# A change to a kernel

A Trainium2 kernel in Tile for eight cores. Each change is traced through the code before it is run; then its result is given, and at the end why.

## The inputs

From the reference program:

~~~python
kernel_name = 'mk_adj_resnorm_d4_adj_r2_6e0825'
~~~

The reference program's inputs, by name, type and shape, before any split over the cores:

~~~text
x: bfloat16 [8, 1024, 64]
adj: bfloat16 [1024, 1024]
L0_gnn_H: bfloat16 [1024, 64]
L0_gnn_W: bfloat16 [64, 64]
L0_gnn_W_ind: bfloat16 [64, 64]
L0_gnn_a_node: bfloat16 [64]
L0_gnn_a_gn: bfloat16 [64]
L0_gnn_a_ge: bfloat16 [64]
L0_gnn_fcW: bfloat16 [64, 128]
L0_gnn_fcb: bfloat16 [128]
L0_gnn_av: bfloat16 [128]
L1_gnn_Wh: bfloat16 [8, 64, 128]
L1_gnn_bh: bfloat16 [8, 128]
L1_gnn_W_out: bfloat16 [1024, 64]
L1_gnn_b_out: bfloat16 [64]
L2_gnn_intervention_value: bfloat16 [1, 64]
L2_gnn_W1: bfloat16 [64, 128]
L2_gnn_b1: bfloat16 [64]
L2_gnn_W2: bfloat16 [64, 64]
L2_gnn_b2: bfloat16 [64]
L3_gnn_W: bfloat16 [64, 64]
L3_gnn_a: bfloat16 [128]
~~~

## The kernel

This version passes the check below. Parts that the changes do not touch are left out, as marked.

~~~python
import numpy as np
import ml_dtypes
import concourse.bass as bass
import concourse.tile as tile
from concourse import mybir
F32 = mybir.dt.float32
BF = mybir.dt.bfloat16
ACT = mybir.ActivationFunctionType
ALU = mybir.AluOpType
AX = mybir.AxisListType
_N_CORES = 8
_GROUPS = [list(range(8))]
_SLOTS = 12
_NEG = -1.0e30
def input_shard_spec():
    return {"x": (("core_a", "core_b", "hbm"), None, None)}
def _windows():
    w = (1.0 + np.arange(1024)) ** -0.5
    w = w / w.mean()
    p = np.clip(0.00390625 * w[:, None] * w[None, :], 0.0, 1.0)
    np.fill_diagonal(p, 1.0)
    pg = np.stack([1.0 - np.prod(1.0 - p[g * 64:(g + 1) * 64], axis=0) for g in range(16)])
# ... lines 23 to 34 left out
    off = np.concatenate([[0], np.cumsum(nb)]) * 128
    return ([int(v) for v in nb], [int(v) for v in nbg], lo.tolist(), wid.tolist(),
            [int(v) for v in top], [int(v) for v in off[:-1]], int(off[-1]))
_NB, _NBG, _LO, _WID, _TOP, _OFF, _SLT = _windows()
_WMAX = max(128, max(max(w) for w in _WID[:4]))
_OKN = 651
_ALL = 127.5
def _constants():
    idx = np.arange(128)
    tri = np.tile(np.triu(np.ones((64, 64), np.float32)), (2, 1))
# ... lines 45 to 49 left out
    iota = np.tile(np.arange(256, dtype=np.float32), (128, 1))
# ... lines 51 to 55 left out
    for k, v in parts.items():
        offs[k] = (n, n + v.shape[1])
        cols.append(v)
        n += v.shape[1]
    return np.ascontiguousarray(np.concatenate(cols, 1)), offs
def kernel(tc, ins, outs):
    _emit(tc, ins, outs, None)
def _emit(tc, ins, outs, dbg):
    nc = tc.nc
    V, S, G, T = nc.vector, nc.scalar, nc.gpsimd, nc.tensor
    def mm(out, lhsT, rhs, start=True, stop=True):
        return T.matmul(out, lhsT, rhs, start=start, stop=stop, skip_group_check=True)
    from contextlib import ExitStack
    with ExitStack() as ctx:
        cp = ctx.enter_context(tc.sbuf_pool(name="consts", bufs=1))
        wp = ctx.enter_context(tc.sbuf_pool(name="work", bufs=1))
        rp = ctx.enter_context(tc.sbuf_pool(name="rot", bufs=2))
        pp = ctx.enter_context(tc.psum_pool(name="psum", bufs=1))
        def pa(name):
            return pp.tile([128, 1024], F32, name=name, tag="A", bufs=2)
        def pb(shape, name, dt=F32):
            return pp.tile(shape, dt, name=name, tag="B", bufs=3)
        def pc_(shape, name, dt=F32):
            return pp.tile(shape, dt, name=name, tag="C", bufs=1)
        home = {}
        def sb(shape, name, dt=BF, tag=None, pool=wp):
            tag = tag or name
            return home.setdefault(tag, pool).tile(shape, dt, name=name, tag=tag)
        def cb(shape, name, dt=BF, tag=None):
            return sb(shape, name, dt, tag, cp)
        S.preload_act_table_set("exp_and_others")
        cnp, coff = _constants()
        cst_d = nc.inline_tensor(cnp.astype(ml_dtypes.bfloat16), name="kconst")
        cst = cb([128, cnp.shape[1]], "cst")
        def cc(k, p0=0, p1=128):
            a, b = coff[k]
            return cst[p0:p1, a:b]
        def load(shape, name, src, eng=None, dt=BF):
            t_ = cb(shape, name, dt)
            (eng or nc.sync).dma_start(out=t_[:], in_=src)
            return t_
        col = lambda k: ins[k][:].rearrange("(p o) -> p o", o=1)
        row = lambda k: ins[k][:].rearrange("(o f) -> o f", o=1).to_broadcast([128, 64])
# ... lines 99 to 122 left out
        lod = nc.inline_tensor(np.tile(np.concatenate([np.array(_LO, np.float32).T.reshape(-1),
# ... lines 124 to 130 left out
        adjT = cb([128, 8, 1024], "adjT")
        QQ = cb([128, 8, 2, 8, 64], "QQ")
        for mt in range(8):
            nc.sync.dma_start_transpose(out=adjT[:, mt, :], in_=ins["adj"][:, mt * 128:(mt + 1) * 128])
        rep_d = nc.inline_tensor(np.tile(np.eye(64), (1, 8)).astype(ml_dtypes.bfloat16), name="krep")
        for hf in range(2):
            r = slice(64 - hf * 64, 128 - hf * 64)
            nc.sync.dma_start(out=QQ[r, :, hf, :, :].rearrange("p t h j -> p t (h j)"),
                              in_=rep_d[:, :][:, None, :].to_broadcast([64, 8, 512]))
        bo = load([128, 64], "bo", row("L1_gnn_b_out"), nc.gpsimd)
        iv = load([64, 1], "iv", ins["L2_gnn_intervention_value"][0, :].rearrange("(p o) -> p o", o=1), nc.gpsimd)
        W1 = load([64, 128], "W1", ins["L2_gnn_W1"][:, :], nc.gpsimd)
        W2 = cb([64, 2, 64], "W2")
        nc.gpsimd.dma_start(out=W2[:, 0, :], in_=ins["L2_gnn_W2"][:, :])
        b1 = cb([128, 1], "b1")
        nc.gpsimd.dma_start(out=b1[0:64, :], in_=col("L2_gnn_b1"))
        nc.gpsimd.dma_start(out=b1[64:128, :], in_=col("L2_gnn_b1"))
        b2 = load([64, 1], "b2", col("L2_gnn_b2"), nc.gpsimd)
        b2B = load([128, 64], "b2B", row("L2_gnn_b2"), nc.gpsimd)
        W3 = load([64, 64], "W3", ins["L3_gnn_W"][:, :], nc.gpsimd)
        a3 = load([64, 2], "a3", ins["L3_gnn_a"][:].rearrange("(o p) -> p o", p=64), nc.gpsimd)
        ones = cb([128, 128], "ones")
        G.memset(ones[:], 1.0)
        okt = cb([128, _OKN], "okt")
        okn = [0]
        def okay(src, op, val, eng=None):
            sh = list(src.shape)
            n = int(np.prod(sh[1:]))
            o = okt[0:sh[0], okn[0]:okn[0] + n]
            if len(sh) == 3:
                o = o.rearrange("p (a b) -> p a b", a=sh[1])
            elif len(sh) == 4:
                o = o.rearrange("p (a b c) -> p a b c", a=sh[1], b=sh[2])
            (eng or G).tensor_scalar(o, src, val, None, op)
            okn[0] += n
        navc = cb([128, 1], "navc")
        V.tensor_scalar(navc[:], fca[:, 1:2], -1.0, None, ALU.mult)
        fcbf = cb([128, 1], "fcbf", F32)
        V.tensor_copy(fcbf[:], fca[:, 0:1])
        pidx4 = cb([128, 1], "pidx4", F32)
        V.tensor_scalar(pidx4[:], cc("pidx"), 4.0, None, ALU.add)
        eps = cb([128, 1], "eps", F32)
        V.memset(eps[:], 1e-5)
        def layernorm(pre, outs_, parts=2, ordered=False):
            n = 8 // parts
            for i in range(parts):
                c = slice(i * n, i * n + n)
                st = rp.tile([128, n, 6], F32, name="ln_st", tag="ln_st")
                ag = rp.tile([128, n, 2], F32, name="ln_ag", tag="ln_ag")
                for t in range(n):
                    V.bn_stats(st[:, t, :], pre[:, i * n + t, :])
                for t in range(n):
                    V.bn_aggr(ag[:, t, :], st[:, t, :])
                lnv = rp.tile([128, n], F32, name="ln_ln", tag="ln_ln")
                with tc.issue_after(rstd_i.ins) if ordered and i else ExitStack():
                    S.activation(lnv[:], ag[:, :, 1], ACT.Ln, bias=eps[:])
                rstd = rp.tile([128, n], F32, name="ln_rstd", tag="ln_rstd")
                rstd_i = S.activation(rstd[:], lnv[:], ACT.Exp, scale=-0.5)
                cent = rp.tile([128, n, 64], F32, name="ln_cent", tag="ln_cent")
                V.tensor_tensor(cent[:], pre[:, c, :], ag[:, :, 0:1].to_broadcast([128, n, 64]), ALU.subtract)
                for eng, o in outs_:
                    eng.tensor_tensor(o[:, c, :], cent[:], rstd[:, :, None].to_broadcast([128, n, 64]), ALU.mult)
        ps = pb([64, 1024], "ps_xT", BF)
        for t in range(8):
            T.transpose(ps[:, t * 128:(t + 1) * 128], xn[:, t, :], I128)
        xT = cb([64, 1024], "xT")
        S.activation(xT[:], ps[:], ACT.Copy)
        maskN = cb([128, 8, 2, 64], "maskN")
        V.tensor_scalar(maskN[:, :, 0, :], Hn[:], 0.0, None, ALU.is_gt)
        V.tensor_copy(maskN[:, :, 1, :], maskN[:, :, 0, :])
        ps = pb([128, 512], "ps_mT", BF)
        for t in range(8):
            T.transpose(ps[(t // 4) * 64:(t // 4) * 64 + 64, (t % 4) * 128:(t % 4) * 128 + 128], maskN[:, t, 0, :], I128)
        maskP = cb([128, 512], "maskP")
        V.tensor_copy(maskP[:], ps[:])
        ps = pb([64, 64], "ps_wt", BF)
        T.transpose(ps[:], Wx[:, 0:64], I64)
        WT = cb([64, 64], "WT")
        V.tensor_copy(WT[:], ps[:])
        ps = pb([64, 2], "ps_wa")
        mm(ps[:], WT[:], avec[:])
        V.tensor_copy(Wx[:, 64:66], ps[:])
        bg = tc.high_priority(-4000)
        bg.__enter__()
        pct = pc_([128, 8, 16], "ps_cnt")
        for t in range(8):
            for mt in range(8):
                mm(pct[:, mt, t * 2:t * 2 + 2], adjN[:, t, mt * 128:(mt + 1) * 128], cc("half"))
        mem = sb([128, 8, 16], "mem")
        V.tensor_scalar(mem[:], pct[:], 1.0, None, ALU.min)
        prk_ = pc_([128, 8, 16], "ps_rank")
        for mt in range(8):
            mm(prk_[:, mt, :], cc("triu"), mem[:, mt, :], start=mt == 0, stop=False)
        for mt in range(7):
            mm(prk_[:, mt + 1:8, :], ones[:], mem[:, mt:mt + 1, :].to_broadcast([128, 7 - mt, 16]), start=False)
        key = sb([128, 8, 16], "rkey", F32)
        V.tensor_tensor(key[:], prk_[:], mem[:], ALU.mult)
        V.tensor_tensor(key[:], key[:], lot[:, 0:128].rearrange("p (a g) -> p a g", g=16), ALU.subtract)
        kl = sb([128, 8, 8, 2], "kl")
        V.tensor_copy(kl[:].rearrange("p t m g -> p m t g"), key[:].rearrange("p m (t g) -> p m t g", g=2))
        iotaW = cb([128, _WMAX, 16], "iotaW")
        G.tensor_copy(iotaW[:], cc("iota")[:, 1:_WMAX + 1][:, :, None].to_broadcast([128, _WMAX, 16]))
        LN = cb([128, 2, _SLT], "LN")
        negc = cb([128, 1], "negc", F32)
        V.memset(negc[:], _NEG)
        for t in range(8):
            for hf in range(2):
# ... lines 238 to 242 left out
        def selectors(t):
            W = max(_WID[t])
            if t < 4:
# ... lines 246 to 250 left out
                Sel[t] = [[sel[:, 0:_WID[t][mt], 2 * mt + hf] for hf in range(2)] for mt in range(8)]
                return
            sel = cb([128, sum(_WID[t]), 2], f"sel{t}")
            sl = []
            o = 0
            for mt in range(8):
                W = _WID[t][mt]
# ... lines 258 to 276 left out
        we = sb([128, 8], "we", F32)
        S.activation(we[:].rearrange("p (a t) -> p a t", a=2), sl0[:], ACT.Exp)
        hN = cb([128, 8, 65], "hN")
        S.activation(hN[:].rearrange("p (a t) f -> p a t f", a=2)[:, :, :, 0:64], phv[:, :, :, 0:64], ACT.Copy)
# ... lines 281 to 290 left out
        for hf in range(2):
            r = slice(hf * 64, hf * 64 + 64)
            mm(pcum[r, :], tri[r, :], maskP[r, :])
        rden = sb([128, 1], "rden", F32)
# ... lines 295 to 298 left out
        ex = sb([128, 64], "ex", F32)
        S.activation(ex[:], aggn[:, 1, :], ACT.Exp)
        yN = cb([128, 8, 65], "yN")
        S.activation(yN[:, :, 0:64], psy[:], ACT.Copy)
        G.memset(yN[:, :, 64:65], 1.0)
        keyP = cb([128, 512], "keyP")
        V.tensor_tensor(keyP[:], pcum[:], maskP[:], ALU.mult)
        V.tensor_scalar(ex[:], ex[:], 1.0, -1.0, ALU.min, ALU.add)
        heN = sb([128, 64], "heN")
        V.tensor_tensor(heN[:], ex[:], aggn[:, 1, :], ALU.max)
# ... lines 309 to 320 left out
        t1 = sb([128, 128], "t1")
        S.activation(t1[:], pst[:], ACT.Tanh, bias=fcbf[:])
        OHs = cb([128, 4, 512], "OHs")
        for k in range(3):
# ... lines 325 to 327 left out
        wb = gw[:, 1:2]
        S.activation(wb, pse[:], ACT.Exp)
        pcn = pa("ps_cumN")
        pcnv = pcn[:].rearrange("p (a c) -> p a c", a=2)[:, :, 0:256].rearrange("p a (t e) -> p a t e", t=4)
        for t in range(8):
            r = slice((t // 4) * 64, (t // 4) * 64 + 64)
            mm(pcnv[:, t // 4, t % 4, :], maskP[r, (t % 4) * 128:(t % 4) * 128 + 128], tri[r, :])
        keyN = cb([128, 8, 66], "keyN")
        V.tensor_tensor(keyN[:, :, 0:64].rearrange("p (a t) e -> p a t e", a=2), pcnv,
                        maskN[:, :, 0, :].rearrange("p (a t) e -> p a t e", a=2), ALU.mult)
        rem = sb([128, 8], "rem")
        V.tensor_scalar(rem[:].rearrange("p (a t) -> p a t", a=2), pcnv[:, :, :, 63], 3.0, 0.0, ALU.subtract, ALU.max)
        pbs = pb([128, 8], "ps_base")
        mm(pbs[:], cc("tris"), rem[:])
# ... lines 342 to 371 left out
        bg.__enter__()
        g1, g2 = tc.issue_after(dve_gate.ins), tc.issue_after(pe_gate.ins)
        g1.__enter__()
        g2.__enter__()
# ... lines 376 to 383 left out
        V.tensor_tensor(W0[:], WhT[:, :, None, :].to_broadcast([128, 8, 2, 64]),
                        WhT[:, :, 63:64, None].to_broadcast([128, 8, 2, 64]), ALU.subtract)
        Wb = sb([128, 8, 2, 64], "Wb", BF, "G2")
        V.tensor_copy(Wb[:], W0[:])
# ... lines 388 to 401 left out
        B2 = cb([128, 8, 64], "B2")
        S.activation(B2[:], ps[:], ACT.Copy, scale=0.01)
        def gather(out, t, lhs, bk, swap=False):
            started = set()
            for mt in range(8):
                W = _WID[t][mt]
                for hf in range(2):
                    lo = _LO[2 * t + hf][mt]
                    x0, x1_ = max(lo, bk * 512), min(lo + W, bk * 512 + 512)
                    if x0 < x1_:
                        o = (64 - hf * 64) if swap else hf * 64
                        mm(out[o:o + 64, x0 - bk * 512:x1_ - bk * 512], lhs(mt, hf),
                           Sel[t][mt][hf][:, x0 - lo:x1_ - lo], start=hf not in started, stop=False)
                        started.add(hf)
        def neg(t):
            for bk in range((_NB[t] + 3) // 4):
                pn = pc_([128, 512], "ps_N")
                gather(pn, t, lambda mt, hf: adjT[:, mt, t * 128 + hf * 64:t * 128 + hf * 64 + 64], bk, True)
                for hf in range(2):
                    r = slice(64 - hf * 64, 128 - hf * 64)
                    n = min(_TOP[2 * t + hf] - bk * 512, 512)
                    o = _OFF[t] + bk * 512
                    if n > 0:
                        S.activation(LN[r, hf, o:o + n], pn[r, 0:n], ACT.Identity, scale=-_NEG, bias=negc[r, :])
        for t in (0, 1, 4, 5):
            neg(t)
# ... lines 428 to 433 left out
        for hf in range(2):
            r = slice(hf * 64, hf * 64 + 64)
            mm(plv[:, hf, :, 0:3], I128, hN[:, hf * 4:hf * 4 + 4, 64:65].to_broadcast([128, 4, 3]), stop=False)
            for t in range(4):
                mm(plv[:, hf, t, 3:4], OHn[:, :, hf * 4 + t], hN[:, hf * 4 + t, 64:65], start=False, stop=False)
        for t in range(4):
            for k in range(4):
                for hf in range(2):
                    r = slice(hf * 64, hf * 64 + 64)
                    mm(pgw[:, hf, t, k, :], OHs[r, k, t * 128:(t + 1) * 128], gw[r, :], start=False)
        betaf = sb([128, 8, 4], "betaf", F32)
        beta = sb([128, 8, 4], "beta")
        S.activation(betaf[:].rearrange("p (a t) k -> p a t k", a=2), plv, ACT.Tanh, scale=0.5)
        V.tensor_scalar(beta[:], betaf[:], 0.5, 0.5, ALU.mult, ALU.add)
        U = cb([128, 8, 65, 4], "U")
# ... lines 449 to 452 left out
        for t2 in range(4):
            pD = pa("ps_D")
            pDv = pD[:].rearrange("p (a b k f) -> p a b k f", a=2, b=2, k=4)
            for a in range(2):
                t = t2 * 2 + a
                r = slice((t // 4) * 64, (t // 4) * 64 + 64)
                mm(pDv[:, a, 0, 0:3, :], I128, hN[:, t:t + 1, 0:64].to_broadcast([128, 3, 64]), stop=False)
                mm(pDv[:, a, 0, 3, :], OHn[:, :, t], hN[:, t, 0:64], start=False, stop=False)
                for k in range(4):
                    mm(pDv[:, a, :, k, :], OHs[r, k, (t % 4) * 128:(t % 4) * 128 + 128],
                       aggn[r, :, :].rearrange("p a f -> p (a f)"), start=False)
            tq = slice(t2 * 2, t2 * 2 + 2)
            DA = rp.tile([128, 2, 2, 64, 4], BF, name="DA", tag="P", bufs=3)
            after = tc.issue_after(E_i[t2 - 2].ins) if t2 >= 2 else ExitStack()
            with after:
                S.activation(DA[:].rearrange("p a b f k -> p (a b) k f"), pDv.rearrange("p a b k f -> p (a b) k f"),
                             ACT.Copy)
            z = rp.tile([128, 2, 64, 4], BF, name="z", tag="z")
            V.tensor_tensor(z[:], DA[:, :, 0], beta[:, tq, None, :].to_broadcast([128, 2, 64, 4]), ALU.mult)
            V.tensor_tensor(z[:], z[:], DA[:, :, 1], ALU.add)
            E = rp.tile([128, 2, 64, 4], BF, name="E", tag="E")
# ... lines 474 to 538 left out
            pre = sb([128, 8, 64], "pre", F32, "pre")
            pre_gate = V.tensor_tensor(pre[:], pm[:], q0[:], ALU.add)
            return pre, pre_gate, q0_i
        pre, pre_gate, q0_i = pair_attention(pair, True)
# ... lines 543 to 555 left out
        def turn(a):
            for t in range(a * 4, a * 4 + 4):
                for hf in range(2):
                    r = slice(hf * 64, hf * 64 + 64)
                    g = T.transpose(ps[r, t, :], xa[r, t, :], eye[r, hf * 64:hf * 64 + 64])
            V.tensor_copy(xaX[:, a * 4:a * 4 + 4, :], ps[:, a * 4:a * 4 + 4, :])
            return g
        def query(t):
            pq = pb([128, 8, 64], "ps_q")
            for h in range(8):
                for hf in range(2):
                    r = slice(hf * 64, hf * 64 + 64)
                    mm(pq[r, h, :], A2[r, h, :], xaX[r, t, :], start=h == 0, stop=False)
            prod = rp.tile([128, 8, 64], BF, name="prod", tag="prod")
            V.tensor_tensor(prod[:], pq[:], xaX[:, t:t + 1, :].to_broadcast([128, 8, 64]), ALU.mult)
            g = mm(pq[:].rearrange("p h j -> p (h j)"), cc("cneg"), prod[:].rearrange("p h j -> p (h j)"), start=False)
            S.activation(QQ[0:64, t, 0, :, :], pq[0:64, :, :], ACT.Copy)
            V.tensor_copy(QQ[64:128, t, 1, :, :], pq[64:128, :, :])
            return g
        Vs = cb([128, _SLT // 128, 2, 64], "Vs")
        def keys(t):
            keys_x(t)
            keys_v(t)
        def keys_x(t):
            for bk in range((_NB[t] + 3) // 4):
                px = pc_([128, 512], "ps_x")
                gather(px, t, lambda mt, hf: xa[:, mt, :], bk)
                for hf in range(2):
                    r = slice(hf * 64, hf * 64 + 64)
                    n = min(_TOP[2 * t + hf] - bk * 512, 512)
                    o = _OFF[t] + bk * 512
                    if n > 0:
                        V.tensor_copy(LN[r, hf, o:o + n], px[r, 0:n])
        def keys_v(t):
            lst = [(b, hf) for b in range(_NB[t]) for hf in range(2) if b < _NBG[2 * t + hf]]
            for c in range(0, len(lst), 8):
                part = lst[c:c + 8]
                pv = pb([128, 8, 64], "ps_V")
                for i, (b, hf) in enumerate(part):
                    mm(pv[:, i, :], LN[:, hf, _OFF[t] + b * 128:_OFF[t] + (b + 1) * 128], eye[:, hf * 64:hf * 64 + 64])
                o = (_OFF[t] // 128) * 2 + c
                g = V.tensor_copy(Vs[:].rearrange("p b a f -> p (b a) f")[:, o:o + len(part), :], pv[:, 0:len(part), :])
            return g
# ... lines 599 to 615 left out
        def scores(t, u):
            pS = pa("ps_S")
            for i, (hf, b) in enumerate(u):
                q = slice(_OFF[t] + b * 128, _OFF[t] + (b + 1) * 128)
                mm(pS[:, i * 512:(i + 1) * 512], LN[:, hf, q], QQ[:, t, hf, :, :].rearrange("p h j -> p (h j)"))
            P = rp.tile([128, 1024], BF, name="P", tag="P", bufs=3)
            n = len(u) * 512
            S.activation(P[:, 0:n], pS[:, 0:n], ACT.Exp)
            return P
        def values(t, u, last, P):
            first = t not in pU
            if first:
                pU[t] = pb([128, 4, 2, 64], "ps_U")
            for i, (hf, b) in enumerate(u):
                for hp in range(4):
                    mm(pU[t][:, hp, hf, :], P[:, i * 512 + hp * 128:i * 512 + hp * 128 + 128],
                       Vs[:, _OFF[t] // 128 + b, hf, :], start=first and i == 0 and hp == 0, stop=False)
        def hidden(t):
            pu = pU.pop(t)
            V.reciprocal(rhA[:, t], pu[:, :, :, 63])
            un = rp.tile([128, 4, 2, 64], BF, name="un", tag="z")
            V.tensor_tensor(un[:], pu[:], rhA[:, t, :, :, None].to_broadcast([128, 4, 2, 64]), ALU.mult)
            pt = pb([128, 512], "ps_uT", BF)
            for hp in range(4):
                T.transpose(pt[:, hp * 128:hp * 128 + 128], un[:, hp, :, :].rearrange("p a f -> p (a f)"), I128)
            ut = rp.tile([128, 8, 64], BF, name="ut", tag="E")
            V.tensor_copy(ut[:].rearrange("p h j -> p (h j)"), pt[:])
            return t, ut
        def hidden2(t, ut):
# ... lines 645 to 650 left out
            R = rp.tile([128, 8, 2, 64], BF, name="R", tag="R", bufs=2)
# ... lines 652 to 663 left out
        HK = cb([66, 1024], "HK", BF, "OHn")
        HQ = cb([66, 1024], "HQ", BF, "OHp")
        G.memset(V2[:, :, 64:65], 1.0)
        G.memset(HK[64:66, :], 1.0)
        def out_prologue(t0, t1):
# ... lines 669 to 674 left out
            hx = rp.tile([128, n, 66], BF, name="hx", tag="prod")
# ... lines 676 to 684 left out
        def out_scores(nh, m2):
            pS = pa("ps_S2")
            cols = slice(nh * 512, nh * 512 + 512)
            for i in range(2):
                mt = 2 * m2 + i
                mm(pS[:, i * 512:i * 512 + 512], HK[:, mt * 128:(mt + 1) * 128], HQ[:, cols], stop=False)
                mm(pS[:, i * 512:i * 512 + 512], I128, negT[:, mt, cols], start=False)
            P = rp.tile([128, 2, 512], BF, name="P", tag="P", bufs=3)
            S.activation(P[:].rearrange("p a b -> p (a b)"), pS[:], ACT.Exp)
            return nh, m2, P
        pO = {}
        def out_values(nh, m2, P):
            if nh not in pO:
                pO[nh] = pb([128, 4, 65], "ps_O")
            for i in range(2):
                mt = 2 * m2 + i
                for t in range(4):
                    mm(pO[nh][:, t, :], P[:, i, t * 128:(t + 1) * 128], V2[:, mt, :],
                       start=m2 == 0 and i == 0 and t == 0, stop=mt == 7)
        def keep_warm(n):
            pw = pc_([128, 512], "ps_warm")
            for _ in range(n):
                mm(pw[:], I128, adjT[:, 0, 0:512])
# ... lines 708 to 710 left out
        def out_finish(a):
            c = slice(a * 4, a * 4 + 4)
            V.reciprocal(ro[:, c], pO[a][:, :, 64])
            V.tensor_tensor(oo[:, c, :], pO[a][:, :, 0:64], ro[:, c, None].to_broadcast([128, 4, 64]), ALU.mult)
            V.scalar_tensor_tensor(oo[:, c, :], oo[:, c, :], 0.01, oo[:, c, :], ALU.mult, ALU.max)
            V.tensor_tensor(pre1[:, c, :], oo[:, c, :], x1[:, c, :], ALU.add)
# ... lines 717 to 720 left out
        def finish_hidden():
            hidden2(*hid)
            for at, a, b in ((4, 0, 4), (6, 4, 7), (7, 7, 8)):
                if hid[0] == at:
                    out_prologue(a, b)
        for i, (t, u, last) in enumerate(units):
            P = scores(t, u)
# ... lines 728 to 762 left out
        with tc.issue_after(xa_gate.ins), tc.issue_after(xx_gate.ins):
# ... lines 764 to 800 left out
            V.tensor_copy(wa3[:], ps[:, 0:128])
        with tc.high_priority(-200), tc.issue_after(xa_gate.ins):
            kw = sb([128, 8, 16], "kw", F32, "pd_")
            G.tensor_tensor(kw[:], key[:], lot[:, 128:256].rearrange("p (a g) -> p a g", g=16), ALU.subtract)
            okay(kw[:], ALU.is_le, 0.0)
            km = sb([128, 8, 16], "km", F32, "ps_")
            G.tensor_tensor(km[:], key[:], mem[:], ALU.mult)
            G.tensor_tensor(km[:], km[:], mem[:], ALU.subtract)
            okay(km[:], ALU.is_ge, 0.0)
            okay(we[:], ALU.is_lt, 1e25)
# ... lines 811 to 827 left out
        def fill(n):
            for _ in range(n):
                mm(pbin[:, 192:508], I128, adjT[:, 0, 0:316], start=False, stop=False)
        def binary(i0, i1):
            for i in range(i0, i1):
                dd = Db[i // 8][:, (i % 8) * 128:(i % 8 + 1) * 128]
                mm(pbin[:, 0:128], dd, dd, start=i == 0, stop=i == 63)
        binary(0, 24)
        for t in range(8):
            for h2 in range(4):
                for hf in range(2):
                    o = 128 + t * 8 + h2 * 2 + hf
                    mm(pbin[:, o:o + 1], QQ[:, t, hf, 2 * h2:2 * h2 + 2, :].rearrange("p h j -> p (h j)"),
                       eye[:, hf * 64 + 63:hf * 64 + 64], start=False, stop=False)
        pre = pre1
        x2 = cb([128, 8, 64], "x2", F32)
        xb2 = cb([128, 8, 64], "xb2")
        layernorm(pre[:], [(V, xb2[:]), (G, x2[:])])
        if dbg is not None and "x2" in dbg:
            nc.sync.dma_start(out=dbg["x2"][:, :].rearrange("(t p) f -> p t f", p=128), in_=x2[:])
        x2c_i, v_i = [None], [None]
        def layer2(x2, xb2):
# ... lines 850 to 854 left out
            for step in range(3):
                ph = [pb([128, 256], "ps_h2") for _ in range(2)]
                u = rp.tile([128, 2, 2, 2, 64], BF, name="u", tag="z")
                def gathered(tiles, c, first=False, last=False):
                    for i, mt in enumerate(tiles):
                        for hf in range(2):
                            st = first if isinstance(first, bool) else first[hf]
                            mm(ph[c][hf * 64:hf * 64 + 64, :], u[:, (mt % 4) // 2, mt // 4, mt % 2, :],
                               adjT[:, mt, hf * 512 + c * 256:hf * 512 + c * 256 + 256],
                               start=st and i == 0, stop=last and i == len(tiles) - 1)
                def rectified(c):
                    hT[c] = rp.tile([128, 256], BF, name="hT", tag="E")
                    S.activation(hT[c][:], ph[c][:], ACT.Relu, bias=(b1f if step == 0 else b1e)[:])
                if step == 0:
                    pua = pa("ps_u")
                    pu = [pua[:, k * 512:k * 512 + 256].rearrange("p (t f) -> p t f", t=4) for k in range(2)]
                    for a in range(2):
                        cols = slice(a * 512, a * 512 + 512)
                        own = slice(a * 64, a * 64 + 64)
                        for t in range(a * 4, a * 4 + 4):
                            for k in range(1 + a):
                                T.transpose(ps[k * 64:k * 64 + 64, t * 128:(t + 1) * 128], xb2[:, t, :], I128)
                        fill((3, 3)[a])
                        rows = slice(0, 64 + 64 * a)
                        V.tensor_copy(vT[rows, cols], ps[rows, cols])
                        if a == 0:
# ... lines 881 to 889 left out
                        for c in range(2):
                            gathered(range(a * 4, a * 4 + 4), c, (False, a == 0), a == 1)
                            if a == 1:
                                rectified(c)
                else:
                    hs = list(hT)
                    for q in range(2):
                        pua = pa("ps_u")
                        for t in range(2):
                            for k in range(2):
                                r = slice(k * 64, k * 64 + 64)
                                mm(pua[:, k * 512 + t * 64:k * 512 + t * 64 + 64], hs[q][r, t * 128:t * 128 + 128],
                                   L2M[r, 1, :])
                        V.tensor_tensor(u[:, q], pua[:].rearrange("p (k c) -> p k c", k=2)[:, :, 0:128].rearrange(
                            "p k (t f) -> p k t f", t=2), uc[:, None, None, :].to_broadcast([128, 2, 2, 64]), ALU.add)
                        for k in range(2):
                            r = slice(k * 64, k * 64 + 64)
                            mm(ph[q][r, :], L2M[r, 0, :], hs[q][r, :], start=q == 0, stop=False)
                        for c in range(2):
                            gathered([q * 2, q * 2 + 4, q * 2 + 1, q * 2 + 5], c, q == 0 and c == 1, q == 1)
                            if q == 1:
                                rectified(c)
            pvs = [pb([128, 4, 64], "ps_v") for _ in range(2)]
            for q in range(2):
                for t in range(2):
                    for k in range(2):
                        r = slice(k * 64, k * 64 + 64)
                        v_i[0] = mm(pvs[k][:, q * 2 + t, :], hT[q][r, t * 128:t * 128 + 128], L2T[r, 2, :])
            pre = sb([128, 8, 64], "pre2", F32, "pre")
            for a in range(2):
                V.tensor_tensor(pre[:, a * 4:a * 4 + 4, :], pvs[a][:], x2c[:, a * 4:a * 4 + 4, :], ALU.add)
            return pre
        pre = layer2(x2, xb2)
        adjP = negT
        with tc.high_priority(-200), tc.issue_after(x2c_i[0].ins):
            for mt in (1, 3, 0, 2, 4, 5, 6, 7):
                G.tensor_copy(adjP[:, mt, :].rearrange("m (t p) -> m t p", t=8),
                              adjT[:, mt, :].rearrange("m (p t) -> m t p", t=8))
        with tc.issue_after(v_i[0].ins):
            binary(24, 64)
        bin_ = sb([128, 128], "bin_", F32, "pd_")
        with tc.high_priority(-100):
            V.tensor_tensor(bin_[:], pbin[:, 0:128], I128, ALU.mult)
            okay(bin_[:], ALU.is_le, 0.0)
        xb3 = cb([128, 8, 64], "xb3", BF, "maskP")
        layernorm(pre[:], [(V, xb3[:])])
        if dbg is not None and "x3" in dbg:
            d3 = sb([128, 8, 64], "d3", F32, "fc")
            V.tensor_copy(d3[:], xb3[:])
# ... lines 939 to 947 left out
        for a in range(2):
            c = slice(a * 512, a * 512 + 512)
            for t in range(a * 4, a * 4 + 4):
                T.transpose(ps[:, t * 128:(t + 1) * 128], xb3[:, t, :], I128)
# ... lines 952 to 956 left out
            if a == 0:
                S.activation(R3v[:, 0:64, :], pe1v[:, 0:64, :], ACT.Exp, scale=0.8)
            fill((0, 0)[a])
        E2 = sb([128, 8], "E2", F32)
        S.activation(E2[:].rearrange("p (a t) -> p a t", a=2), pwv[:, :, :, 64], ACT.Exp)
        S.activation(R3v[:, 64:128, :], pe1v[:, 64:128, :], ACT.Exp, scale=0.8)
        F2 = sb([128, 8], "F2", F32)
        S.activation(F2[:].rearrange("p (a t) -> p a t", a=2), pwv[:, :, :, 64], ACT.Exp, scale=0.2)
        nF2 = sb([128, 8], "nF2", F32)
        V.tensor_scalar(nF2[:], F2[:], -1.0, None, ALU.mult)
        e12 = sb([128, 2, 4, 2], "e12", F32)
        S.activation(e12[:], pwv[:, :, :, 64:66], ACT.Square)
        okay(e12[:], ALU.is_lt, 900.0)
        with tc.high_priority(-400):
            okay(rhA[:].rearrange("p t a b -> p t (a b)"), ALU.is_lt, 1e31)
            okay(rhA[:].rearrange("p t a b -> p t (a b)"), ALU.is_gt, 1e-30)
# ... lines 973 to 981 left out
        FW = sb([128, 8, 65], "FW", BF, "keyN")
# ... lines 983 to 987 left out
        x3r = sb([128, 8, 64], "x3r", F32, "fd")
        with tc.high_priority(-60):
            S.activation(x3r[:], px[:], ACT.Copy)
        pO = [pb([128, 4, 65], "ps_O3") for _ in range(2)]
# ... lines 992 to 994 left out
        for mt in (1, 3, 5, 7):
            Ps[mt] = sb([128, 1024], f"P3_{mt}", BF, {1: "pairT", 3: "R2", 5: "G1", 7: "G2"}[mt])
            S.activation(Ps[mt][:], R3[:], ACT.Relu, scale=E2[:, mt:mt + 1], bias=nF2[:, mt:mt + 1])
            if split[mt] is G:
                G.tensor_tensor(Ps[mt][:], Ps[mt][:], adjP[:, mt, :], ALU.mult)
        opened = []
        def linear(tiles):
            for m in tiles:
                for t in range(8):
                    mm(pO[t // 4][:, t % 4, :], adjP[:, m, t * 128:(t + 1) * 128], FW[:, m, :],
                       start=not opened and t % 4 == 0, stop=False)
                opened.append(m)
        linear([1, 3])
        for i, mt in enumerate(order):
            if mt not in split:
                Ps[mt] = rp.tile([128, 1024], BF, name="P3", tag="R" if mt == 6 else "P", bufs=2 if mt == 6 else 3)
                V.tensor_scalar(Ps[mt][:], R3[:], E2[:, mt:mt + 1], F2[:, mt:mt + 1], ALU.mult, ALU.max)
            if split.get(mt) is not G:
                V.tensor_tensor(Ps[mt][:], Ps[mt][:], adjP[:, mt, :], ALU.mult)
            P3v = Ps[mt][:].rearrange("m (t p) -> m t p", t=8)
            for t in range(8):
                mm(pO[t // 4][:, t % 4, :], P3v[:, t, :], Wh3[:, mt, :], start=False, stop=i == 7)
            linear(([5], [7], [], [], [], [], [], [])[i])
        assert okn[0] == _OKN, okn
        spare = sb([128, 1], "spare")
        S.activation(spare[:], pbin[:, 192:193], ACT.Copy)
        oks = sb([128, 1], "oks", F32)
        S.activation(okt[:], okt[:], ACT.Copy, accum_out=oks[:])
        okl = sb([128, 9], "okl")
        G.tensor_scalar(okl[:, 8:9], oks[:], _OKN - 0.5, None, ALU.is_gt)
        r3 = sb([128, 8], "r3", F32)
        o3 = sb([128, 8, 64], "o3", F32, "fa")
        for a in range(2):
            V.reciprocal(r3[:, a * 4:a * 4 + 4], pO[a][:, :, 64])
        V.tensor_scalar(okl[:, 0:8], r3[:], 1e20, None, ALU.is_lt)
        if dbg is not None and "ok" in dbg:
            nc.sync.dma_start(out=dbg["ok"][:, :], in_=okt[:])
        okm = sb([128, 1], "okm")
        V.tensor_reduce(okm[:], okl[:], axis=AX.X, op=ALU.min)
        pok = pbin[:, 511:512]
        mm(pok, ones[:], okm[:])
        bad = sb([128, 1], "bad", mybir.dt.int32)
        V.tensor_scalar(bad[:], pok, _ALL, None, ALU.is_lt)
        pre3 = sb([128, 8, 64], "pre3", F32, "Vs")
        e3 = sb([128, 8, 64], "e3", F32, "fb")
        q3 = sb([128, 8, 64], "q3", F32, "fc")
        for a in range(2):
            c = slice(a * 4, a * 4 + 4)
            V.tensor_tensor(o3[:, c, :], pO[a][:, :, 0:64], r3[:, c, None].to_broadcast([128, 4, 64]), ALU.mult)
            S.activation(e3[:, c, :], o3[:, c, :], ACT.Exp)
            V.scalar_tensor_tensor(q3[:, c, :], o3[:, c, :], 0.0, x3r[:, c, :], ALU.max, ALU.add)
            V.scalar_tensor_tensor(pre3[:, c, :], e3[:, c, :], 1.0, q3[:, c, :], ALU.min, ALU.add)
        def slow():
            def gat_rows(KT, hN_, D, nt, An):
                pS = pa("ps_gs")
                for c in range(2):
                    mm(pS[:, c * 512:c * 512 + 512], KT[:, nt * 128:nt * 128 + 128], KT[:, c * 512:c * 512 + 512])
                sc = sb([128, 1024], "gs_s", F32, "sel0")
                V.tensor_tensor(sc[:], pS[:], An[:, nt, :], ALU.mult)
                zz = sb([128, 1024], "gs_z", BF, "sel2")
                V.tensor_scalar(zz[:], sc[:], 0.0, -1e16, ALU.is_equal, ALU.mult)
                V.tensor_tensor(sc[:], sc[:], zz[:], ALU.add)
                return attend(sc, [hN_[:, mt, 0:D] for mt in range(8)], D)
            def attend(sc, vals, D):
                mx = sb([128, 1], "gs_m", F32)
                V.reduce_max(mx[:], sc[:], axis=AX.X)
                V.tensor_scalar(mx[:], mx[:], -1.0, None, ALU.mult)
                den = sb([128, 1], "gs_d", F32)
                Pf = rp.tile([128, 1024], BF, name="Pf", tag="P", bufs=3)
                S.activation(Pf[:], sc[:], ACT.Exp, bias=mx[:], accum_out=den[:])
                pt = pb([128, 1024], "ps_gT", BF)
                for mt in range(8):
                    T.transpose(pt[:, mt * 128:mt * 128 + 128], Pf[:, mt * 128:mt * 128 + 128], I128)
                PT = rp.tile([128, 1024], BF, name="PT", tag="P", bufs=3)
                V.tensor_copy(PT[:], pt[:])
                pn = pb([128, 128], "ps_gn")
                for mt in range(8):
                    mm(pn[:, 0:D], PT[:, mt * 128:mt * 128 + 128], vals[mt], start=mt == 0, stop=mt == 7)
                rd = sb([128, 1], "gs_r", F32)
                V.reciprocal(rd[:], den[:])
                return pn, rd
            def turned(tiles, name, tag, n=64):
                pt = pb([n, 1024], "ps_tu", BF)
                for t in range(8):
                    T.transpose(pt[:, t * 128:t * 128 + 128], tiles[t], I128)
                o = cb([n, 1024], name, BF, tag)
                V.tensor_copy(o[:], pt[:])
                return o
            def elu(dst, src, tmp):
                V.tensor_scalar(tmp, src, 0.0, None, ALU.min)
                S.activation(tmp, tmp, ACT.Exp)
                V.tensor_scalar(dst, src, 0.0, None, ALU.max)
                V.scalar_tensor_tensor(dst, tmp, -1.0, dst, ALU.add, ALU.add)
            def masked(dst, sc, mk, neg_, tmp):
                V.tensor_scalar(tmp, mk, 1.0, neg_, ALU.subtract, ALU.mult)
                V.tensor_tensor(dst, sc, mk, ALU.mult)
                V.tensor_tensor(dst, dst, tmp, ALU.add)
            def rows_of(view):
                An = cb([128, 8, 1024], "An", BF, "adjN")
                for t in range(8):
                    pt = pb([128, 1024], "ps_An", BF)
                    for mt in range(8):
                        T.transpose(pt[:, mt * 128:mt * 128 + 128], view(t, mt), I128)
                    V.tensor_copy(An[:, t, :], pt[:])
                return An
            An = rows_of(lambda t, mt: adjT[:, mt, t * 128:t * 128 + 128])
            xTs = turned([xn[:, t, :] for t in range(8)], "xTs", "xT")
# ... lines 1102 to 1117 left out
            den = sb([128, 1], "gs_d", F32)
            S.activation(tm[:], sl[:], ACT.Exp, bias=mx[0:64], accum_out=den[0:64])
            rd = sb([128, 1], "gs_r", F32)
            V.reciprocal(rd[0:64], den[0:64])
# ... lines 1122 to 1126 left out
            alT = rp.tile([128, 8, 64], BF, name="s_alT", tag="z")
# ... lines 1128 to 1139 left out
            for t in range(8):
                mm(pg_[:], alT[:, t, :], hs[:, t, 0:64], start=t == 0, stop=t == 7)
            ag = sb([64, 64], "s_ag")
            V.tensor_copy(ag[:], pg_[:])
            agf = sb([64, 64], "s_agf", F32, "gej")
            V.tensor_copy(agf[:], pg_[:])
# ... lines 1146 to 1149 left out
            V.tensor_copy(heb[:, 0, :], hef[:])
            V.tensor_copy(heb[:, 1, :], ag[:])
            pt = pb([64, 3, 128], "ps_sT", BF)
            T.transpose(pt[:, 0, 0:64], heb[:, 0, :], I64)
# ... lines 1154 to 1160 left out
            ts = sb([128, 64], "s_ts", BF, "heT")
            S.activation(ts[:], pp_[:, 0, :], ACT.Tanh, bias=fcbf[:])
            avB = sb([128, 128], "s_avB", BF, "t1")
            V.tensor_copy(avB[:], fca[:, 1:2].to_broadcast([128, 128]))
# ... lines 1165 to 1169 left out
            for e0 in range(0, 64, 16):
                pS = pa("ps_sB")
                for e in range(16):
                    ec = sb([64, 128], "s_ec", BF, "heb")
                    V.tensor_copy(ec[:], eye[0:64, e0 + e:e0 + e + 1].to_broadcast([64, 128]))
                    mm(pS[:, e * 64:e * 64 + 64], ec[:], ag[:])
                V.tensor_copy(agB[:, e0:e0 + 16, :].rearrange("p e f -> p (e f)"), pS[:])
            gs = sb([128, 8, 64], "s_g", F32, "fa")
            for t in range(8):
# ... lines 1179 to 1184 left out
                den = sb([128, 1], "gs_d", F32)
                S.activation(lc[:], lc[:], ACT.Exp, bias=mx[:], accum_out=den[:])
                rd = sb([128, 1], "gs_r", F32)
                V.reciprocal(rd[:], den[:])
                V.tensor_scalar(lc[:], lc[:], rd[:], None, ALU.mult)
                S.activation(lt[:], sg[:, 1, :], ACT.Tanh, scale=0.5, bias=hg[:, t:t + 1])
                V.tensor_scalar(lt[:], lt[:], 0.5, 0.5, ALU.mult, ALU.add)
                for c in range(4):
                    es = slice(c * 16, c * 16 + 16)
                    dm = sb([128, 2, 16, 64], "s_d", F32, "LN")
                    d, m = dm[:, 0], dm[:, 1]
                    V.tensor_tensor(d, hs[:, t:t + 1, 0:64].to_broadcast([128, 16, 64]), agB[:, es, :], ALU.subtract)
                    V.tensor_tensor(d, d, lt[:, es, None].to_broadcast([128, 16, 64]), ALU.mult)
                    V.tensor_tensor(d, d, agB[:, es, :], ALU.add)
# ... lines 1199 to 1202 left out
                    if c == 0:
                        V.tensor_copy(gs[:, t, :], gp[:])
                    else:
                        V.tensor_tensor(gs[:, t, :], gs[:, t, :], gp[:], ALU.add)
            ys = cb([128, 8, 65], "s_y", BF, "U")
# ... lines 1208 to 1212 left out
            prs = rp.tile([128, 8, 2, 64], BF, name="s_pair", tag="E")
# ... lines 1214 to 1224 left out
            xas = cb([128, 8, 64], "s_xa", BF, "xa")
            layernorm(pre_s[:], [(V, xas[:]), (G, x1s[:])])
            xT1 = turned([xas[:, t, :] for t in range(8)], "s_xT1", "xT")
            hacc = sb([128, 8, 64], "s_hacc", F32, "fa")
            V.memset(hacc[:], 0.0)
            with tc.For_i(0, 8, 1) as h:
                whs = sb([64, 128], "s_wh", BF, "t1")
                V.tensor_copy(whs[:], Wh[:, bass.ds(h, 1), :].rearrange("p o d -> p (o d)"))
# ... lines 1233 to 1265 left out
            hTo = turned([hbs[:, t, :] for t in range(8)], "s_hTo", "xT")
            pre_s = sb([128, 8, 64], "s_pre1", F32, "pre")
            for nt in range(8):
                pn, rd = gat_rows(hTo, hbs, 64, nt, An)
# ... lines 1270 to 1274 left out
            xb2s = cb([128, 8, 64], "s_xb2", BF, "xb2")
            layernorm(pre_s[:], [(V, xb2s[:]), (G, x2s[:])])
            pre_s = layer2(x2s, xb2s)
            xb3s = cb([128, 8, 64], "s_xb3", BF, "maskP")
            layernorm(pre_s[:], [(V, xb3s[:])])
            xT3 = turned([xb3s[:, t, :] for t in range(8)], "s_xT3", "xT")
            An3 = rows_of(lambda t, mt: adjT[:, mt, :].rearrange("m (p t) -> m t p", t=8)[:, t, :])
            wa2 = sb([64, 128], "s_wa2", BF, "t1")
            V.tensor_copy(wa2[:], W3T[:, 64:65].to_broadcast([64, 128]))
            w3s = rp.tile([128, 8, 64], BF, name="s_w3", tag="z")
            pw_ = pb([128, 8, 64], "ps_s4")
            for t in range(8):
                mm(pw_[:, t, :], xT3[:, t * 128:t * 128 + 128], W3T[:, 0:64])
            V.tensor_copy(w3s[:], pw_[:])
            x3v_ = xT3[:].rearrange("f (p t) -> f t p", t=8)
            pe_ = pb([128, 8], "ps_s5")
            px_ = pb([128, 8, 64], "ps_s6", BF)
            for t in range(8):
                mm(pe_[:, t:t + 1], x3v_[:, t, :], W3T[:, 65:66])
                T.transpose(px_[:, t, :], x3v_[:, t, :], I64)
            e1s = sb([128, 8], "s_e1", F32)
            V.tensor_copy(e1s[:], pe_[:])
            x3s = sb([128, 8, 64], "s_x3", F32, "fd")
            V.tensor_copy(x3s[:], px_[:])
            oS = sb([128, 8, 64], "s_o3", F32, "fa")
            for t in range(8):
                pS = pa("ps_s7")
                for c in range(2):
                    mm(pS[:, c * 512:c * 512 + 512], wa2[:], xT3[:, c * 512:c * 512 + 512])
                sc = sb([128, 1024], "s_sc3", F32, "sel0")
                V.tensor_scalar(sc[:], pS[:], e1s[:, t:t + 1], None, ALU.add)
                V.scalar_tensor_tensor(sc[:], sc[:], 0.2, sc[:], ALU.mult, ALU.max)
                m3 = sb([128, 1024], "s_m3", BF, "sel2")
                V.tensor_scalar(m3[:], An3[:, t, :], 0.0, None, ALU.is_gt)
                tm3 = sb([128, 1024], "s_tm3", F32, "LN")
                masked(sc[:], sc[:], m3[:], 9e15, tm3[:])
                pn, rd = attend(sc, [w3s[:, mt, :] for mt in range(8)], 64)
                V.tensor_scalar(oS[:, t, :], pn[:, 0:64], rd[:], None, ALU.mult)
            es_ = sb([128, 8, 64], "s_es", F32, "fb")
            elu(oS[:], oS[:], es_[:])
            V.tensor_tensor(pre3[:], oS[:], x3s[:], ALU.add)
        redo = nc.values_load(bad[0:1, 0:1], min_val=0, max_val=1)
        xo = cb([128, 512], "xo")
        with tc.If(redo > 0, preferred_fallthrough_block=False) as arm:
            slow()
            layernorm(pre3[:], [(V, xo[:].rearrange("p (t f) -> p t f", t=8))], ordered=True)
        with arm.Else():
            layernorm(pre3[:], [(V, xo[:].rearrange("p (t f) -> p t f", t=8))], ordered=True)
        if dbg is not None:
            nc.sync.dma_start(out=dbg["o"][:, :].rearrange("(p t) f -> p (t f)", p=128), in_=xo[:])
            return
        ov = outs[0][:, :, :].rearrange("r (p t) f -> p r (t f)", p=128)
        ev = [QQ[:, 2 * i:2 * i + 2].rearrange("p t a h j -> p (t a h j)").rearrange("p (r f) -> p r f", r=8)
              for i in range(2)]
        with tc.collective(replica_groups=_GROUPS, shared_outs=ev, sems=2) as cl:
            for i in range(2):
                cl.remote_dma_broadcast_einops(ev[i], xo[:, i * 256:i * 256 + 256], remote_sem=cl.sems[i],
                                               repeat="R p f -> S p R f")
            for i in range(2):
                cl.wait_inc(cl.sems[i], 16, acquire=[ev[i]])
        for i in range(2):
            nc.sync.dma_start(out=ov[:, :, i * 256:i * 256 + 256], in_=ev[i])
~~~

## The check

Each version is built for the chip and then run in the instruction-level simulator with its race detector on. The run must end, and the outputs must be finite and agree with the reference within bounds. A version can fail by a data race, a semaphore race, a deadlock, NaN or inf, wrong values, a read of memory that it has not written, or a refusal by the build. The simulator fills memory that was never written with NaN and refuses most reads of bytes that still belong to an earlier tile. Tile gives a tile its slot at its first write; tiles of one tag take their slots in the order in which the code first writes them, while other ready work may be reordered; a deadlock over slots is found when the kernel is built.

## Change 1, to the kernel above

~~~diff
--- before.py
+++ after.py
@@ -173,23 +173,29 @@
         V.memset(eps[:], 1e-5)
         def layernorm(pre, outs_, parts=2, ordered=False):
             n = 8 // parts
+            last = None
             for i in range(parts):
-                c = slice(i * n, i * n + n)
-                st = rp.tile([128, n, 6], F32, name="ln_st", tag="ln_st")
-                ag = rp.tile([128, n, 2], F32, name="ln_ag", tag="ln_ag")
-                for t in range(n):
-                    V.bn_stats(st[:, t, :], pre[:, i * n + t, :])
-                for t in range(n):
-                    V.bn_aggr(ag[:, t, :], st[:, t, :])
-                lnv = rp.tile([128, n], F32, name="ln_ln", tag="ln_ln")
-                with tc.issue_after(rstd_i.ins) if ordered and i else ExitStack():
-                    S.activation(lnv[:], ag[:, :, 1], ACT.Ln, bias=eps[:])
-                rstd = rp.tile([128, n], F32, name="ln_rstd", tag="ln_rstd")
-                rstd_i = S.activation(rstd[:], lnv[:], ACT.Exp, scale=-0.5)
-                cent = rp.tile([128, n, 64], F32, name="ln_cent", tag="ln_cent")
-                V.tensor_tensor(cent[:], pre[:, c, :], ag[:, :, 0:1].to_broadcast([128, n, 64]), ALU.subtract)
-                for eng, o in outs_:
-                    eng.tensor_tensor(o[:, c, :], cent[:], rstd[:, :, None].to_broadcast([128, n, 64]), ALU.mult)
+                cent, rstd, last = centred(pre, i * n, n, last if ordered else None)
+                scaled(cent, rstd, i * n, n, outs_)
+        def centred(pre, t0, n, after=None):
+            c = slice(t0, t0 + n)
+            st = rp.tile([128, n, 6], F32, name="ln_st", tag="ln_st")
+            ag = rp.tile([128, n, 2], F32, name="ln_ag", tag="ln_ag")
+            for t in range(n):
+                V.bn_stats(st[:, t, :], pre[:, t0 + t, :])
+            for t in range(n):
+                V.bn_aggr(ag[:, t, :], st[:, t, :])
+            lnv = rp.tile([128, n], F32, name="ln_ln", tag="ln_ln")
+            with tc.issue_after(after.ins) if after is not None else ExitStack():
+                S.activation(lnv[:], ag[:, :, 1], ACT.Ln, bias=eps[:])
+            rstd = rp.tile([128, n], F32, name="ln_rstd", tag="ln_rstd")
+            last = S.activation(rstd[:], lnv[:], ACT.Exp, scale=-0.5)
+            cent = rp.tile([128, n, 64], F32, name="ln_cent", tag="ln_cent")
+            V.tensor_tensor(cent[:], pre[:, c, :], ag[:, :, 0:1].to_broadcast([128, n, 64]), ALU.subtract)
+            return cent, rstd, last
+        def scaled(cent, rstd, t0, n, outs_):
+            for eng, o in outs_:
+                eng.tensor_tensor(o[:, t0:t0 + n, :], cent[:], rstd[:, :, None].to_broadcast([128, n, 64]), ALU.mult)
         ps = pb([64, 1024], "ps_xT", BF)
         for t in range(8):
             T.transpose(ps[:, t * 128:(t + 1) * 128], xn[:, t, :], I128)
@@ -1043,7 +1049,9 @@
             V.tensor_tensor(o3[:, c, :], pO[a][:, :, 0:64], r3[:, c, None].to_broadcast([128, 4, 64]), ALU.mult)
             S.activation(e3[:, c, :], o3[:, c, :], ACT.Exp)
             V.scalar_tensor_tensor(q3[:, c, :], o3[:, c, :], 0.0, x3r[:, c, :], ALU.max, ALU.add)
-            V.scalar_tensor_tensor(pre3[:, c, :], e3[:, c, :], 1.0, q3[:, c, :], ALU.min, ALU.add)
+            if a == 0:
+                V.scalar_tensor_tensor(pre3[:, c, :], e3[:, c, :], 1.0, q3[:, c, :], ALU.min, ALU.add)
+                ready = centred(pre3[:], 0, 4)
         def slow():
             def gat_rows(KT, hN_, D, nt, An):
                 pS = pa("ps_gs")
@@ -1319,7 +1327,11 @@
             slow()
             layernorm(pre3[:], [(V, xo[:].rearrange("p (t f) -> p t f", t=8))], ordered=True)
         with arm.Else():
-            layernorm(pre3[:], [(V, xo[:].rearrange("p (t f) -> p t f", t=8))], ordered=True)
+            xv = [(V, xo[:].rearrange("p (t f) -> p t f", t=8))]
+            scaled(ready[0], ready[1], 0, 4, xv)
+            V.scalar_tensor_tensor(pre3[:, 4:8, :], e3[:, 4:8, :], 1.0, q3[:, 4:8, :], ALU.min, ALU.add)
+            rest = centred(pre3[:], 4, 4)
+            scaled(rest[0], rest[1], 4, 4, xv)
         if dbg is not None:
             nc.sync.dma_start(out=dbg["o"][:, :].rearrange("(p t) f -> p (t f)", p=128), in_=xo[:])
             return
~~~

### Trace

1. Hunks, in order.
 - `layernorm` is split: `centred` writes `ln_st`, `ln_ag`, `ln_ln`, `ln_rstd`, `ln_cent` (pool `rp`, bufs 2) and returns `cent, rstd, last`; `scaled` does the final multiply. The ordering argument becomes `after`.
 - In the tail loop over `a`, the write of `pre3[:, c, :]` now happens only for a = 0, and `ready = centred(pre3[:], 0, 4)` follows it. Buffers: `pre3` (tag "Vs"), `e3` ("fb"), `q3` ("fc"), `ln_*`.
 - In `arm.Else()`, the layernorm call becomes `scaled(ready...)`, the write of `pre3[:, 4:8, :]` from `e3` and `q3`, `centred(pre3[:], 4, 4)` and a second `scaled`. The If arm's text is unchanged.

2. Does the refactored `layernorm` compute the same? With parts=2, n = 4. Trip i=0: `centred(pre, 0, 4, None)`, c = 0:4, `bn_stats` on tiles 0..3, then `scaled(cent, rstd, 0, 4, outs_)` on o[:, 0:4]. Trip i=1: t0 = 4, tiles 4..7, and `last` is the Exp of trip 0 when `ordered`, so `issue_after(after.ins)` gives the edge that `rstd_i` gave. With `ordered=False` the argument is None and an empty `ExitStack()` is entered. `centred` and `scaled` are bound before any call of `layernorm` runs. The order of allocations within one part is unchanged. Closed by `cent, rstd, last = centred(...)` followed at once by `scaled(...)`.

3. Tail loop, a=0: c = 0:4. `e3[:, 0:4]` is written by the Exp, `q3[:, 0:4]` by V, then `pre3[:, 0:4]` by V. `centred` reads `pre[:, 0..3, :]` and `pre[:, 0:4, :]` only, so all bytes read have been written under that name. `eps` was set far above. Trip a=1 writes `o3`, `e3`, `q3` for 4:8 and leaves `pre3[:, 4:8]` unwritten. In the Else arm those are filled before `centred(pre3[:], 4, 4)` reads tiles 4..7. In the If arm `V.tensor_tensor(pre3[:], oS[:], x3s[:], ALU.add)` writes all eight tiles before layernorm. No unwritten read on either arm.

4. Operands of the moved instructions: `scalar_tensor_tensor` on V with SBUF fp32 inputs from partition 0, min then add, the same form as before. `scaled` is V with `cent` and a broadcast of `rstd`, output into the bf16 `xo`. All start at partition 0, so the quadrant hazard that the Trainium skill's VectorE page describes for two SBUF inputs does not arise. No PSUM bank is newly touched.

5. Lifetimes of `ready`'s tiles. `cent` and `rstd` of `ready` are first written before `tc.If` and last read by `scaled(ready[0], ready[1], 0, 4, xv)` in Else. Meanwhile the If arm calls `layernorm` several times from `slow()` and once after it, each asking for two `ln_cent` and two `ln_rstd` tiles. Tags have bufs=2. Does the arm starve? One slot is held by `ready`; the other serves arm part 0, whose `cent` dies at its own `scaled`, and then part 1. If slots come from a free pool, as the language describes, one slot suffices serially. `ln_st`, `ln_ag` and `ln_ln` of `ready` are dead before the If. So this tag pair fits, with less overlap; under strict rotation it would not, but nothing printed shows that. Closed provisionally by `bufs=2` of `rp`.

6. Lifetimes of `e3` and `q3`, which also now extend into Else through `V.scalar_tensor_tensor(pre3[:, 4:8, :], e3[:, 4:8, :], 1.0, q3[:, 4:8, :], ...)`. Which tiles of the If arm share their tags? `e3 = sb([128, 8, 64], "e3", F32, "fb")`. In `slow()`: `es_ = sb([128, 8, 64], "s_es", F32, "fb")`. The same tag "fb". `sb` puts a tag in the pool it was first used with, which is `wp` or `cp`; both have bufs=1. So "fb" has one slot.

7. Following that one slot. Before the change: `e3` had its last accessor in the `pre3` write of a=1, ahead of `values_load` and the If. Its release came there, so `es_` could take the slot at its first write, `V.tensor_scalar(tmp, src, 0.0, None, ALU.min)` in `elu(oS[:], oS[:], es_[:])`. After the change: accessors of `e3` are the Exp writes (a=0, a=1), the a=0 `pre3` write, and the Else read of `e3[:, 4:8, :]`. A tile's release depends on all its accessors, so `e3` is released only after the instruction in Else.

8. Can the Else instruction come before the first write of `es_`? `slow()` is inside `with tc.If(...)`, and `with arm.Else()` follows it directly. An If block is scheduled as a discrete unit, and its contents do not interleave with anything outside. So the first write of `es_` in the If arm waits for a slot which `e3` holds; `e3` is released after an instruction of the Else arm, and so not before the If block, a discrete unit, has ended; and the block cannot end without `es_`. The single slot gives no alternative. That is a cycle over a slot, and it is in the built program whatever value `bad` has, because both arms are always traced.

9. Might the two arms being exclusive at run time save it? At run time the If arm need never read `e3`, so sharing would be harmless data-wise. But the release is defined by recorded accessors, and the Else read is one of them; no printed line marks `e3` as dead on entry to the If arm. Nor does any line give `e3` a second slot: `sb` passes no `bufs`, and both `wp` and `cp` say `bufs=1`.

10. Other tags of the same kind. "fa": `o3` is last read by `q3`'s write of a=1 and by the Exp, both before the If, so `gs`, `hacc` and `oS` are unaffected. "fd": `x3r` is last read by `q3`, also ahead of the If. "fc": `q3` now lives into Else as well; a printed `d3` uses "fc" only under `dbg`, and any use of "fc" in the left-out lines of `slow()` cannot be told. "Vs": `pre3` was alive over both arms already. One proven collision is enough.

11. Races and values on the path that would run (Else): `scaled` on 0:4, the `pre3` write on 4:8, `centred`, `scaled` are all through Tile's recorded dependencies, and the arithmetic equals the old one. Nothing further arises.

12. Weighing. The refactor and the arithmetic are sound; the held `ready` tiles leave one of two slots. The fault certain on every schedule is the lone "fb" slot: held by `e3` through the If block, required by `es_` in the If arm. It does not depend on data, and it is met while the kernel is being built, before any simulation. The forecast is a deadlock over slots found by the build.

Verdict before the run: it deadlocks (chance of passing: 6 in 100).

### Result

The version deadlocked.

~~~text
concourse.bass_interp.DeadlockException: Deadlock detected!
Tile q0_4209 (needed by I-4210, InstTensorScalarPtr from kernel.py::542) is waiting for a slot of tag 'fb' of pool 'work' (bufs=1); all of that tag's slots are held by e3_3095.
Tile s_hacc_4264 (needed by I-4265, InstMemset from kernel.py::1237) is waiting for a slot of tag 'fa' of pool 'work' (bufs=1); all of that tag's slots are held by pm_4211.
If the tiles on a line above must be live at the same time, raise bufs= for their tag or give some of them another tag.
Core 0, ins I-4214, InstTensorTensor from kernel.py::546 deadlocked waiting for instruction I-4210, InstTensorScalarPtr from kernel.py::542 to complete in instruction I-4214
Core 0, ins I-4219, InstBNStats from kernel.py::185 deadlocked waiting for instruction I-4214, InstTensorTensor from kernel.py::546 to complete in instruction I-4219
Core 0, ins I-4220, InstBNStats from kernel.py::185 deadlocked waiting for instruction I-4214, InstTensorTensor from kernel.py::546 to complete in instruction I-4220
Core 0, ins I-4223, InstBNStatsAggregate from kernel.py::187 deadlocked waiting for instruction I-4219, InstBNStats from kernel.py::185 to complete in instruction I-4223
Core 0, ins I-4224, InstBNStatsAggregate from kernel.py::187 deadlocked waiting for instruction I-4220, InstBNStats from kernel.py::185 to complete in instruction I-4224
Core 0, ins I-4228, InstActivation from kernels/tile_ow
~~~

## Trying a fix

Steps 6 to 8 found it: `e3_3095` holds the one slot of "fb" until Else. The first tile refused is `q0_4209` (I-4210, line 542), ahead of the `es_` they named. `s_hacc_4264` waits on `pm_4211` downstream. `q3` on "fc" is held alike. Writing `pre3[:, 4:8]` early frees both.

~~~diff
--- before.py
+++ after.py
@@ -1050,6 +1050,6 @@
             S.activation(e3[:, c, :], o3[:, c, :], ACT.Exp)
             V.scalar_tensor_tensor(q3[:, c, :], o3[:, c, :], 0.0, x3r[:, c, :], ALU.max, ALU.add)
+            V.scalar_tensor_tensor(pre3[:, c, :], e3[:, c, :], 1.0, q3[:, c, :], ALU.min, ALU.add)
             if a == 0:
-                V.scalar_tensor_tensor(pre3[:, c, :], e3[:, c, :], 1.0, q3[:, c, :], ALU.min, ALU.add)
                 ready = centred(pre3[:], 0, 4)
         def slow():
@@ -1330,5 +1330,4 @@
             xv = [(V, xo[:].rearrange("p (t f) -> p t f", t=8))]
             scaled(ready[0], ready[1], 0, 4, xv)
-            V.scalar_tensor_tensor(pre3[:, 4:8, :], e3[:, 4:8, :], 1.0, q3[:, 4:8, :], ALU.min, ALU.add)
             rest = centred(pre3[:], 4, 4)
             scaled(rest[0], rest[1], 4, 4, xv)
~~~

Every accessor of `e3` and `q3` now stands before the If, so "fb" and "fc" are free for `slow()`, and no space is added. `pre3` lived over both arms already. The risk the first fault may hide is `ready`: it keeps one of two slots of `ln_cent` and `ln_rstd` during the If arm. Each `layernorm` part there finishes with its tiles before the next must have them, so the other slot should serve. Chance of passing: 85 in 100.

The patched version passed the check.

The run confirms that `e3` and `q3` fit once nothing in Else reads them, and that `ready` can stay live over the If arm with bufs=2; the patched version was not run on a chip. The patch cures the fault. It gives up the part of the change that delayed the second half's `pre3` write into Else. Separate tags for `e3` and `q3` would be another place to mend, at the cost of SBUF space; that was not tried.

## Why change 1 failed

Two rules of Tile decide the case: a tile's release depends on all its accessors, and an If block is scheduled as a unit. A tile first written before the If and accessed in Else therefore holds its slot through the whole If arm. Before the change, the a = 1 write of `pre3` stood ahead of `values_load`, so both `e3` and `q3` had seen their last reader before the If arm asked for a slot.

On a chip. The build stops while the instructions are being ordered, so no program exists and nothing reaches a chip.

The trace in hindsight. Steps 7 and 8 decided it. The tile they named was `es_`; `q0`, whose declaration stands in left-out lines, asks for the same slot earlier. That it is asked for inside the If arm rests on left-out lines of `slow()` too; the collision with `es_` is in printed code.

Step 10 is right that `o3` does not hold "fa" into the If, but its "`gs`, `hacc` and `oS` are unaffected" is false for `hacc`: its tile also waits, as a consequence of the stall on "fb".

Step 5 closed provisionally on the reading that slots come from a free pool. The patched version keeps `ready` across the If with bufs=2 and passes, which settles that it fits. Step 10's doubt about "fc" remains open for the failing version; the patched version no longer reads `q3` in Else.

To carry over. When an instruction is moved into an Else arm, list every tile it reads or writes that was first written before the If. Each keeps its slot through the If arm, so check that the arm can do with the slots of that tag that remain, counting tiles made in functions that the arm calls. A tag with one slot leaves none.
